# A change to a kernel

A Trainium2 kernel in raw Bass. Each change is traced through the code before it is run; then its result is given, and at the end why.

## The inputs

From the reference program:

~~~python
kernel_name = 'mk_conv_seq_d2_conv_nchw256_258f44'
~~~

The reference program's inputs, by name, type and shape:

~~~text
x: float32 [4, 256, 64, 64]
L0_conv_theta_w: float32 [128, 256]
L0_conv_theta_b: float32 [128]
L0_conv_phi_w: float32 [128, 256]
L0_conv_phi_b: float32 [128]
L0_conv_g_w: float32 [128, 256]
L0_conv_g_b: float32 [128]
L0_conv_w_w: float32 [256, 128]
L0_conv_w_b: float32 [256]
L0_conv_gamma: float32 [256]
L0_conv_beta: float32 [256]
L1_conv_theta_w: float32 [32, 256]
L1_conv_theta_b: float32 [32]
L1_conv_phi_w: float32 [32, 256]
L1_conv_phi_b: float32 [32]
L1_conv_g_w: float32 [128, 256]
L1_conv_g_b: float32 [128]
L1_conv_out_w: float32 [256, 128]
L1_conv_out_b: float32 [256]
L1_conv_gamma: float32 [1]
~~~

## The kernel

This version passes the check below. Parts that the changes do not touch are left out, as marked.

~~~python
from contextlib import ExitStack
import concourse.bass as bass
from concourse import mybir
F32 = mybir.dt.float32
F32R = mybir.dt.float32r
ALU = mybir.AluOpType
ACT = mybir.ActivationFunctionType
AX = mybir.AxisListType
P = 128
B, C, HW = 4, 256, 4096
W_IMG = 64
KT = C // P
CH = 512
NC = HW // CH
NP = B * NC
TL = CH // P
J = HW // 4
JC = J // P
D = C // 8
DV = C // 2
W1 = 2 * D + DV
PCH = CH // 4
NS = NP * TL
LEAD = 11
AHEAD = 2 * TL
LAG = 2
# ... lines 27 to 44 stand in the diff
STAGES = 7
def nonlocal_then_attention(nc, xT_in, x, wpgT, wt, wtT, wwT, ww, ew, woT, bgB, cols, eye, out):
    with ExitStack() as ctx:
        def sb(name, shape, dt=F32):
# ... lines 49 to 66 stand in the diff
        gpool = sb("gpool", [P, GPRING, PCH])
        graw = sb("graw", [P, PCH])
        gT = sb("gT", [P, 2, 2, JC, DV], F32R)
        tp = sb("tp", [2 * D, CH])
# ... lines 71 to 75 left out
        oh = sb("oh", [P, CH], F32R)
        ol = sb("ol", [P, CH], F32R)
        ostage = sb("ostage", [P, KT, CH])
# ... lines 79 to 85 stand in the diff
        nmax = sb("nmax", [P, 2, TL])
        den = sb("den", [P, 2, TL])
        lnden = sb("lnden", [P, TL])
        shift = sb("shift", [P, TL])
        shift_r = sb("shift_r", [P, TL], F32R)
# ... lines 91 to 97 stand in the diff
        scr_w = nc.dram_tensor("scr_w", [2, P, W_SET], F32)
        xin = [sem(f"xin{i}") for i in range(XRING)]
        consts = sem("consts")
        tr_hi = sem("tr_hi")
        tr_lo = sem("tr_lo")
# ... lines 103 to 106 left out
        gram_mm = sem("gram_mm")
# ... lines 108 to 117 left out
        bias_mm = sem("bias_mm")
        bias_ev = sem("bias_ev")
        w_mm = sem("w_mm")
        w_sum = sem("w_sum")
# ... lines 122 to 133 stand in the diff
        phi_pool = sem("phi_pool")
        phi_hi = sem("phi_hi")
# ... lines 136 to 139 left out
        g_mm = sem("g_mm")
        g_raw = sem("g_raw")
        g_bias = sem("g_bias")
        gt_mm = sem("gt_mm")
        gt_hi = sem("gt_hi")
        gt_lo = sem("gt_lo")
        wo_done = sem("wo_done")
# ... lines 147 to 156 left out
        sh_mm = sem("sh_mm")
        sh_ev = sem("sh_ev")
# ... lines 159 to 167 left out
        y_mm = sem("y_mm")
        y_ev = sem("y_ev")
        stored = sem("stored")
        x_v = x.rearrange("b (k p) n -> b p k n", p=P)
        xT_v = xT_in.rearrange("b (c p t) k -> b c p t k", c=NC, p=P)
        out_v = out.rearrange("b (k p) n -> b p k n", p=P)
# ... lines 174 to 180 stand in the diff
        wt_s, wwT_s, wo_s, bgB_s = cst(O_WT, 256), cst(O_WWT, 256), cst(O_WO, 256), cst(O_BGB, P)
        e_s, t1_s, vt_s, evt_s, mrep_s = (kk(mid(o, n)) for o, n in ((O_E, 512), (O_T1, 256), (O_VT, 256), (O_EVT, 256), (O_MREP, 256)))
        gb_s, mn_s, f_s, tsum_s = mid(O_GB, P), mid(O_MN, P), mid(O_F, P), mid(O_TSUM, C)
# ... lines 184 to 189 left out
        def s1_s(b):
            return mid(O_S1 + 512 * (b % 2), 512)
        def hl_s(b):
# ... lines 193 to 207 stand in the diff
            for n in range(NP):
                b, c = divmod(n, NC)
                if n >= XRING:
                    m = n - XRING
                    sp.wait_ge(tr_lo, m + 1)
                    if c in POOL_CHUNKS:
                        sp.wait_ge(acc_done, NC * (m // NC) + c + 1)
# ... lines 215 to 220 stand in the diff
                    sp.wait_ge(xs_lo, p - 1)
                sp.dma_start(xstage[:, p % 2], x_v[b, :, :, c * CH:(c + 1) * CH]).then_inc(xst[p % 2], 16)
            def save_tp(p):
                b, c = divmod(p, NC)
                sp.wait_ge(th_lo, p + 1)
                sp.dma_start(scr_theta[p, 0:D], tph[0:D].bitcast(F32)).then_inc(tp_saved, 16)
                sp.dma_start(scr_theta[p, D:2 * D], tpl[0:D].bitcast(F32)).then_inc(tp_saved, 16)
                sp.wait_ge(phi_lo, p + 1)
                sp.dma_start(scr_phi[b, 0, :, c * PCH:(c + 1) * PCH], phh[D:2 * D].bitcast(F32)).then_inc(tp_saved, 16)
                sp.dma_start(scr_phi[b, 1, :, c * PCH:(c + 1) * PCH], phl[D:2 * D].bitcast(F32)).then_inc(tp_saved, 16)
            def load_theta(m):
                if m >= TH4:
                    sp.wait_ge(e2_mm, TL * (m - TH4 + 1))
                sp.wait_ge(tp_saved, 64 * (m + 1))
                sp.dma_start(theta4[0:2 * D, m % TH4].bitcast(F32), scr_theta[m]).then_inc(th4[m % TH4], 16)
                sp.dma_start(theta4[2 * D:3 * D, m % TH4].bitcast(F32), scr_theta[m, 0:D]).then_inc(th4[m % TH4], 16)
            def load_phi(b):
                sp.wait_ge(tp_saved, 64 * NC * (b + 1))
                if b >= 2:
                    sp.wait_ge(e2_mm, TL * NC * (b - 1))
                for q in range(3):
                    sp.dma_start(phi4[D * q:D * (q + 1), b % 2].bitcast(F32), scr_phi[b, q // 2]).then_inc(ph4, 16)
            def row_shift(m):
                sp.wait_ge(sh_ev, m + 1)
                sp.dma_start(scr_shift[m], shiftT[:]).then_inc(sh_saved, 16)
                sp.wait_ge(sh_saved, 16 * (m + 1))
                sp.dma_start(theta4[3 * D:3 * D + 2, m % TH4].bitcast(F32),
                             scr_shift[m].rearrange("(h r) n -> h (r n)", h=2)).then_inc(sh_row[m % TH4], 16)
            load_x(0)
            load_x(1)
# ... lines 251 to 286 stand in the diff
            nc.gpsimd.memset(smc(S_ONE), 1.0 / HW).then_inc(ones_set, 1)
            pool.wait_ge(ones_set, 1)
            nc.gpsimd.memset(phi4[3 * D:3 * D + 2].bitcast(F32), 1.0).then_inc(one_rows, 1)
            pool.wait_ge(one_rows, 1)
            for n in range(NP):
                b, c = divmod(n, NC)
                if c == 1:
                    pool.wait_ge(xin[(n - 1) % XRING], 16 * ((n - 1) // XRING + 1))
                    pool.wait_ge(xin[n % XRING], 16 * (n // XRING + 1))
                    if b >= 2:
                        pool.wait_ge(tsum, b - 1)
                    nc.gpsimd.tensor_tensor(acc(b), xt_in[:, (n - 1) % XRING], xt_in[:, n % XRING], ALU.add).then_inc(acc_done, 2)
                elif c in POOL_CHUNKS and c > 1:
                    pool.wait_ge(xin[n % XRING], 16 * (n // XRING + 1))
                    pool.wait_ge(acc_done, NC * b + (2 if c == 3 else c if c != 6 else 5))
# ... lines 302 to 313 stand in the diff
                nc.gpsimd.tensor_scalar(tph[0:D], tp[0:D], 1.0, 1.0, ALU.mult, ALU.mult).then_inc(th_hi, 1)
            def theta_lo(p):
                pool.wait_ge(th_hi, p + 1)
                nc.gpsimd.tensor_tensor(tpl[0:D], tp[0:D], tph[0:D], ALU.subtract).then_inc(th_lo, 1)
            def bias_g(p):
                pool.wait_ge(g_raw, p + 1)
                if p >= GPRING:
                    pool.wait_ge(gt_mm, p - GPRING + 1)
                b = p // NC
                nc.gpsimd.tensor_scalar(gpool[:, p % GPRING], graw[:], smc(S_BG + b), 0.0, ALU.add, ALU.add).then_inc(g_bias, 1)
            def probs_hi(s):
                pool.wait_ge(ex2, s + 1)
                if s >= 2:
                    pool.wait_ge(pv_mm, s - 1)
# ... lines 328 to 361 stand in the diff
                    act.wait_ge(mid_ev, STAGES * (b - 2) + 1)
                for m in range(KT):
                    ins = nc.scalar.activation(kk(hl_s(b))[:, m], psum[:, 4 + 2 * (b % 2) + m, 256:512], ACT.Copy, scale=1.0 / HW)
# ... lines 365 to 398 stand in the diff
                if p >= 1:
                    act.wait_ge(th_lo, p)
# ... lines 401 to 412 stand in the diff
                if r == 0 and m >= 2:
                    act.wait_ge(ln_done, m - 1)
                nc.scalar.activation(psum[:, B_E1:B_E1 + 2], psum[:, B_E1:B_E1 + 2], ACT.Exp, bias=nmax[:, m % 2, r:r + 1],
                                     accum_out=den[:, m % 2, r:r + 1]).then_inc(ex1, 1)
                if r == TL - 1:
                    act.wait_ge(ex1, e + 1)
                    if m >= 1:
                        act.wait_ge(sh_all, m)
                    nc.scalar.activation(lnden[:], den[:, m % 2], ACT.Ln).then_inc(ln_done, 1)
            def exponent2(s):
# ... lines 423 to 425 left out
                nc.scalar.activation(expT[:, s % 2], psum[:, B_E2:B_E2 + 2], ACT.Exp).then_inc(ex2, 1)
            def attn_hi(t):
                act.wait_ge(pv_mm, TL * (t + 1))
                if t >= 1:
                    act.wait_ge(y_mm, KT * t)
                nc.scalar.copy(oh[:], psum[:, B_O]).then_inc(o_hi, 1)
            act.wait_ge(variance, 1)
            nc.scalar.activation(smc(S_RT, 2), smc(S_VAR, 2), ACT.Sqrt).then_inc(root, 1)
            nc.scalar.add_instruction(mybir.InstLoadActFuncSet(name=nc.get_next_instruction_name(), act_func_set_id=EXP_LN_SET))
            split_hi(0)
# ... lines 436 to 467 stand in the diff
                nc.tensor.matmul(o, wh, vh, start=start, stop=False)
                nc.tensor.matmul(o, wl, vh, start=False, stop=False)
                return nc.tensor.matmul(o, wh, vl, start=False, stop=stop)
            def gram(n):
                b, c = divmod(n, NC)
                pe.wait_ge(tr_lo, n + 1)
                if c == 0 and b >= 2:
# ... lines 475 to 482 stand in the diff
                o, o2 = psum[:, 2 * (i % 2)], psum[:, 2 * (i % 2) + 1]
                if i == 0:
                    pe.wait_ge(consts, 16 * N_CONST)
# ... lines 486 to 536 left out
            for m in range(KT):
                nc.tensor.transpose(psum[:, B_E1, m * P:(m + 1) * P], sw_s[:, m], ident[:])
# ... lines 539 to 550 stand in the diff
                else:
                    pe.wait_ge(w_sum, b)
# ... lines 553 to 614 stand in the diff
                if r == 0:
                    pe.wait_ge(th4[m % TH4], 32 * (m // TH4 + 1))
                    if m % NC == 0:
                        pe.wait_ge(ph4, 48 * (b + 1))
                if e >= 1:
                    pe.wait_ge(ex1, e)
                else:
                    pe.wait_ge(w_sum, B)
                for h in range(2):
                    ins = nc.tensor.matmul(psum[:, B_E1 + h], theta4[0:3 * D, m % TH4, r * P:(r + 1) * P],
                                           phi4[0:3 * D, b % 2, h * CH:(h + 1) * CH], start=True, stop=True)
                ins.then_inc(e1_mm, 1)
            def energies2(s):
# ... lines 628 to 631 left out
                if s >= 1:
# ... lines 633 to 638 stand in the diff
                ins.then_inc(e2_mm, 1)
            def attend(s):
                t, q = divmod(s, TL)
                b = t // NC
                pe.wait_ge(pt_lo, s + 1)
                if q == 0:
                    if t >= 1:
                        pe.wait_ge(o_lo, t)
                    if t % NC == 0:
                        pe.wait_ge(gt_lo, NC * (b + 1))
                for jj in range(2):
                    ins = split_product(psum[:, B_O], gT[:, b % 2, 0, 2 * q + jj], gT[:, b % 2, 1, 2 * q + jj],
# ... lines 651 to 703 stand in the diff
            steps = [0]
# ... lines 705 to 713 left out
            def pixel_sum(b):
# ... lines 715 to 718 left out
                nc.vector.tensor_reduce(tsum_s, acc(b).rearrange("p t c -> p c t"), AX.X, ALU.add).then_inc(tsum, 1)
            def image_result(b, stage):
# ... lines 721 to 726 stand in the diff
                        ts(mrep_s[:, k], ident[:], 0.0, smc(S_M + 2 * b + k), ALU.mult, ALU.add)
                    ins = tt(mid(O_E, 512), o2, s1_s(b), ALU.add)
# ... lines 729 to 744 left out
                else:
                    for m in range(KT):
                        ins = nc.vector.tensor_tensor_reduce(out=ef[:, O_JUNK + m * P:O_JUNK + (m + 1) * P], in0=o[:, m * P:(m + 1) * P],
# ... lines 748 to 758 stand in the diff
                    gram_sum(b - 1)
# ... lines 760 to 762 left out
                if c == DVE_CHUNKS[1]:
                    m = n - DVE_CHUNKS[1] + DVE_CHUNKS[0]
                    tt(dacc_s, xt_in[:, m % XRING], xt_in[:, n % XRING], ALU.add).then_inc(dacc, 1)
# ... lines 766 to 813 left out
            cp(su_s, psum[:, B_E1, 0:EW]).then_inc(su_ev, 1)
            def weight_sum(b):
                dve.wait_ge(w_mm, b + 1)
                tt(t32(b).rearrange("p (k n) -> p k n", k=KT), psum[:, B_E1:B_E1 + 2, 0:EW], ew_s, ALU.add).then_inc(w_sum, 1)
            def weight_lo(b):
                dve.wait_ge(w_hi, b + 1)
                ta, tb = kk(wmid(b, W_TA, KT * P)), kk(wmid(b, W_TB, KT * P))
# ... lines 821 to 829 stand in the diff
            then(ts(mid(O_GWO, C), wo_s, vc[:, V_G:V_G + 1], None, ALU.mult))
            then(cp(woh[:], mid(O_GWO, C)))
# ... lines 832 to 838 stand in the diff
                    dve.wait_ge(tp_saved, 64 * p)
                nc.vector.tensor_reduce(phip[D:2 * D].rearrange("p (r c) -> p r c", c=W_IMG // 2),
# ... lines 841 to 843 left out
                cp(phh[D:2 * D], phip[D:2 * D]).then_inc(phi_hi, 1)
                dve.wait_ge(phi_hi, p + 1)
                tt(phl[D:2 * D], phip[D:2 * D], phh[D:2 * D], ALU.subtract).then_inc(phi_lo, 1)
            def pool_g(p):
                dve.wait_ge(g_mm, p + 1)
# ... lines 849 to 864 stand in the diff
                if m >= 2 and r == 0:
                    dve.wait_ge(ex1, TL * (m - 1))
                    dve.wait_ge(sh_all, m - 1)
                nc.vector.tensor_reduce(nmax[:, m % 2, r:r + 1], psum[:, B_E1:B_E1 + 2], AX.XY, ALU.max, negate=True).then_inc(mx, 1)
            def make_shift(m):
                dve.wait_ge(ln_done, m + 1)
                tt(shift[:], nmax[:, m % 2], lnden[:], ALU.subtract).then_inc(sh_all, 1)
                dve.wait_ge(sh_all, m + 1)
                cp(shift_r[:], shift[:]).then_inc(sh_hi, 1)
                dve.wait_ge(sh_hi, m + 1)
                if m >= 1:
                    dve.wait_ge(sh_mm, m)
                cp(shift2[:, 0], shift_r[:])
                tt(shift2[:, 1], shift[:], shift_r[:], ALU.subtract).then_inc(sh_two, 1)
            def shift_out(m):
# ... lines 880 to 939 stand in the diff
    from concourse.bass_utils import run_bass_kernel_spmd
# ... lines 941 to 955 left out
        "wpgT": tiles(np.concatenate([a("L0_conv_phi_w"), a("L0_conv_g_w")]).T),
        "wt": a("L0_conv_theta_w"),
        "wtT": tiles(a("L0_conv_theta_w").T),
        "wwT": np.ascontiguousarray(a("L0_conv_w_w").T),
        "ww": tiles(a("L0_conv_w_w")),
        "ew": tiles(np.concatenate([np.eye(C, dtype=f), w1T], 1)),
# ... lines 962 to 975 left out
~~~

## The check

Each version is built for the chip and then run in the instruction-level simulator with its race detector on. The run must end, and the outputs must be finite and agree with the reference within bounds. A version can fail by a data race, a semaphore race, a deadlock, NaN or inf, wrong values, a read of memory that it has not written, or a refusal by the build. The simulator fills memory that was never written with NaN and refuses most reads of bytes that still belong to an earlier tile.

## Change 1, to the kernel above

~~~diff
--- before.py
+++ after.py
@@ -27,18 +27,21 @@
 BN_EPS = 1e-5
 EXP_LN_SET = 6
 XRING = 8
-X1RING = 16
-GPRING = 5
+XTR = 4
+XSR = LEAD + 2
+GPRING = 4
 TH4 = 4
-O_ACC, O_DACC, O_TSUM, O_S1, O_HL = 8192, 10240, 11264, 11520, 12544
-O_E, O_T1, O_GB, O_MN, O_VT, O_EVT, O_F, O_MREP, O_END = \
-    13568, 14080, 14336, 14464, 14592, 14848, 15104, 15232, 15488
-O_T32, O_GWO = 8192, 10240
+O_ACC, O_DACC, O_TSUM, O_S1, O_HL = 12288, 14336, 15360, 15616, 16640
+O_E, O_T1, O_GB, O_MN, O_VT, O_EVT, O_F, O_MREP, O_CST = \
+    17664, 18176, 18432, 18560, 18688, 18944, 19200, 19328, 19584
+O_T32, O_GWO = 12288, 14336
+O_WPG, O_WT, O_WTT, O_WWT, O_WW, O_EW, O_WO, O_BGB, O_END = \
+    [O_CST + o for o in (0, 512, 768, 1024, 1280, 1536, 2432, 2688, 2816)]
 O_V, O_SU, O_SW, O_JUNK = 0, 1040, 1488, 1744
-O_WPG, O_WT, O_WTT, O_WWT, O_WW, O_EW, O_WO, O_BGB, O_CEND = 0, 512, 768, 1024, 1280, 1536, 2432, 2688, 2816
 EW = C + W1
 XG = C + DV
-W_H, W_L, W_TA, W_TB, W_SET = 0, KT * XG, 2 * KT * XG, 2 * KT * XG + KT * P, 2 * KT * XG + 2 * KT * P
+W_XH, W_XL, W_GH, W_GL, W_TA, W_TB, W_SET = 0, KT * C, 2 * KT * C, 2 * KT * C + KT * DV, 2 * KT * XG, 2 * KT * XG + KT * P, 2 * KT * XG + 2 * KT * P
+W_X = W_GH
 S_M, S_TB, S_Q, S_CW, S_WB, S_CB, S_MU, S_DEV, S_VAR, S_S, S_D, S_FB, S_BT, S_BG, S_GB, S_RT, S_AM, S_ONE, S_W = \
     0, 8, 16, 24, 40, 48, 56, 58, 66, 68, 70, 78, 86, 90, 94, 96, 98, 106, 107
 V_BT, V_WB, V_GAM, V_BETA, V_BO, V_BTP, V_BG, V_G, V_BP, V_W = 0, 1, 3, 5, 7, 9, 10, 11, 12, 13
@@ -49,18 +52,18 @@
             return ctx.enter_context(nc.sbuf_tensor(name, shape, dt))
         def sem(name):
             return ctx.enter_context(nc.semaphore(name))
-        with nc.sbuf_tensor("first", [P, X1RING * KT * CH], F32) as first:
+        with nc.sbuf_tensor("first", [P, XSR * 2 * KT * CH], F32) as first:
             pass
-        x1f = sb("x1f", [P, X1RING * KT * CH])
-        x1 = x1f[:, :].rearrange("p (s k n) -> p s k n", s=X1RING, k=KT)
-        xt_in = first[:, :].rearrange("p (s t c) -> p s t c", s=X1RING, t=TL)
+        with nc.sbuf_tensor("first_r", [P, XSR * 2 * KT * CH], F32R) as first_r:
+            pass
+        xs = sb("xs", [P, XSR, 2, KT, CH], F32R)
+        xt_in = first[:, 0:XRING * KT * CH].rearrange("p (s t c) -> p s t c", s=XRING, t=TL)
         xstage = sb("xstage", [P, 2, KT, CH])
-        xsf = sb("xsf", [P, 2 * 2 * KT * CH], F32R)
-        xs = xsf[:, :].rearrange("p (a h k n) -> p a h k n", a=2, h=2, k=KT)
-        xT = xsf[:, :].rearrange("p (a t h c) -> p a t h c", a=2, t=TL, h=2)
         ef = sb("ef", [P, 2 * 2 * CH])
         expT = ef[:, :].rearrange("p (a j n) -> p a j n", a=2, j=2)
         ptf = sb("ptf", [P, 2 * 2 * 2 * CH], F32R)
+        xT_half = [m.rearrange("p (a t h c) -> p a t h c", a=2, t=TL, h=2)
+                   for m in (ptf[:, :], first_r[:, XRING * KT * CH:XRING * KT * CH + 2 * 2 * KT * CH])]
         pT = ptf[:, :].rearrange("p (a h j n) -> p a h j n", a=2, h=2, j=2)
         theta4 = sb("theta4", [P, TH4, CH], F32R)
         phi4 = sb("phi4", [P, 2, J], F32R)
@@ -79,7 +82,6 @@
         wset = sb("wset", [P, 2, W_SET], F32R)
         woh = sb("woh", [P, C], F32R)
         wol = sb("wol", [P, C], F32R)
-        cf = sb("cf", [P, O_CEND])
         ident = sb("ident", [P, P])
         sm = sb("sm", [P, S_W])
         vc = sb("vc", [P, V_W])
@@ -91,7 +93,7 @@
         shift2 = sb("shift2", [P, 2, TL])
         shiftT = sb("shiftT", [2 * TL, P])
         psum = ctx.enter_context(nc.psum_tensor("psum", [P, 8, 512], F32))
-        B_E2, B_E1, B_O, B_X1, B_TG, B_Y = 0, 2, 4, 5, 6, 7
+        B_E2, B_E1, B_O, B_TG, B_Y = 0, 2, 4, 5, 6
         scr_theta = nc.dram_tensor("scr_theta", [NP, 2 * D, CH], F32)
         scr_phi = nc.dram_tensor("scr_phi", [B, 2, D, J], F32)
         scr_shift = nc.dram_tensor("scr_shift", [NP, 2 * TL, P], F32)
@@ -122,12 +124,12 @@
         w_hi = sem("w_hi")
         w_lo = sem("w_lo")
         w_saved = sem("w_saved")
-        w_back = sem("w_back")
+        wx_back = sem("wx_back")
+        wp_back = sem("wp_back")
         xst = [sem(f"xst{i}") for i in range(2)]
         xs_hi = sem("xs_hi")
         xs_lo = sem("xs_lo")
-        x1_mm = sem("x1_mm")
-        x1_ev = sem("x1_ev")
+        xp_mm = sem("xp_mm")
         th_mm = sem("th_mm")
         th_half = sem("th_half")
         th_sum = sem("th_sum")
@@ -174,7 +176,7 @@
         def mid(off, n):
             return first[:, off:off + n]
         def cst(off, n):
-            return cf[:, off:off + n]
+            return first[:, off:off + n]
         def kk(ap):
             return ap.rearrange("p (k n) -> p k n", k=KT)
         wpg_s, wtT_s, ww_s, ew_s = kk(cst(O_WPG, 512)), kk(cst(O_WTT, 256)), kk(cst(O_WW, 256)), kk(cst(O_EW, KT * EW))
@@ -193,15 +195,28 @@
             return mid(O_HL + 512 * (b % 2), 512)
         def t32(b):
             return mid(O_T32 + KT * EW * (b % 2), KT * EW)
+        def xT(n):
+            return xT_half[n % XTR // 2][:, n % 2]
         def smc(off, n=1, parts=P):
             return sm[0:parts, off:off + n]
         def wmid(b, off, n):
             if b < 2:
                 return wset[:, b, off:off + n]
             return ptf[:, (b - 2) * W_SET + off:(b - 2) * W_SET + off + n]
-        N_CONST = 10
+        const_loads = ((ident[:], eye), (vc[:], cols), (cst(O_WPG, 512), wpgT), (cst(O_WTT, 256), wtT), (cst(O_BGB, P), bgB),
+                       (cst(O_WT, 256), wt), (cst(O_WWT, 256), wwT), (cst(O_WW, 256), ww), (cst(O_EW, KT * EW), ew),
+                       (cst(O_WO, 256), woT))
+        N_CONST = len(const_loads)
         POOL_CHUNKS = (0, 1, 3, 4, 6, 7)
         DVE_CHUNKS = (2, 5)
+        def theta_bank(p):
+            return B_TG if p >= LEAD else B_E2 + p % 2
+        def g_bank(p):
+            return B_TG if p >= LEAD else B_Y + p % 2
+        def early(p):
+            first = NC + 1
+            each = AHEAD // (LEAD - first)
+            return range(each * (p - first), each * (p - first + 1)) if p >= first else range(0)
         block = ctx.enter_context(nc.Block())
         @block.sync
         def _(sp):
@@ -215,6 +230,8 @@
                     else:
                         sp.wait_ge(dacc, m // NC + 1)
                 sp.dma_start(xt_in[:, n % XRING], xT_v[b, c]).then_inc(xin[n % XRING], 16)
+                if n >= 2 and n - 2 < N_CONST:
+                    sp.dma_start(*const_loads[n - 2]).then_inc(consts, 16)
             def load_x(p):
                 b, c = divmod(p, NC)
                 if p >= 2:
@@ -251,36 +268,39 @@
             for p in range(LEAD):
                 load_x(p + 2)
                 save_tp(p)
+                if p == NC - 1:
+                    load_phi(0)
+                    for m in range(3):
+                        load_theta(m)
                 if p == 5:
                     sp.wait_ge(w_lo, B)
                     sp.dma_start(scr_w.rearrange("a p n -> p a n"),
                                  ptf[:, 0:2 * W_SET].bitcast(F32).rearrange("p (a n) -> p a n", a=2)).then_inc(w_saved, 16)
-            load_phi(0)
-            for m in range(3):
-                load_theta(m)
             row_shift(0)
             for t in range(NP + 2):
                 p = t + LEAD
+                if t >= 2:
+                    b, c = divmod(t - 2, NC)
+                    sp.wait_ge(y_ev, KT * (t - 1))
+                    sp.dma_start(out_v[b, :, :, c * CH:(c + 1) * CH], ostage[:]).then_inc(stored, 16)
                 if p + 2 < NP:
                     load_x(p + 2)
                 if t + 3 < NP:
                     if (t + 3) % NC == 0:
                         load_phi((t + 3) // NC)
                     load_theta(t + 3)
+                for b in (2, 3):
+                    if t == (0 if b == 2 else NC * (b - 1) - LEAD + 1):
+                        sp.wait_ge(w_saved, 16)
+                        sp.wait_ge(g_mm, NC * (b - 1))
+                        sp.dma_start(wset[:, b % 2, W_X:W_SET].bitcast(F32), scr_w[b - 2, :, W_X:W_SET]).then_inc(wp_back, 16)
+                    if t == NC * (b - 1) + 1:
+                        sp.wait_ge(xp_mm, KT * NC * (b - 1))
+                        sp.dma_start(wset[:, b % 2, 0:W_X].bitcast(F32), scr_w[b - 2, :, 0:W_X]).then_inc(wx_back, 16)
                 if t + 1 < NP:
                     row_shift(t + 1)
                 if p < NP:
                     save_tp(p)
-                for b in (2, 3):
-                    if t == (0 if b == 2 else NC * (b - 1) - LEAD + 1):
-                        sp.wait_ge(w_saved, 16)
-                        sp.wait_ge(g_mm, NC * (b - 1))
-                        sp.wait_ge(x1_mm, KT * NC * (b - 1))
-                        sp.dma_start(wset[:, b % 2].bitcast(F32), scr_w[b - 2]).then_inc(w_back, 16)
-                if 1 <= t <= NP:
-                    b, c = divmod(t - 1, NC)
-                    sp.wait_ge(y_ev, KT * t)
-                    sp.dma_start(out_v[b, :, :, c * CH:(c + 1) * CH], ostage[:]).then_inc(stored, 16)
             sp.wait_ge(stored, 16 * NP)
         @block.gpsimd
         def _(pool):
@@ -302,12 +322,13 @@
                     nc.gpsimd.tensor_tensor(acc(b), acc(b), xt_in[:, n % XRING], ALU.add).then_inc(acc_done, 2 if c - 1 in DVE_CHUNKS else 1)
             def split_hi(p):
                 pool.wait_ge(xst[p % 2], 16 * (p // 2 + 1))
-                pool.wait_ge(g_mm, p - 1)
-                pool.wait_ge(x1_mm, KT * (p - 1))
-                nc.gpsimd.tensor_scalar(xs[:, p % 2, 0], xstage[:, p % 2], 1.0, 1.0, ALU.mult, ALU.mult).then_inc(xs_hi, 1)
+                if p >= XSR:
+                    pool.wait_ge(xp_mm, KT * (p - XSR + 1))
+                nc.gpsimd.tensor_scalar(xs[:, p % XSR, 0], xstage[:, p % 2], 1.0, 1.0, ALU.mult, ALU.mult).then_inc(xs_hi, 1)
             def split_lo(p):
                 pool.wait_ge(xs_hi, p + 1)
-                nc.gpsimd.tensor_tensor(xs[:, p % 2, 1], xstage[:, p % 2], xs[:, p % 2, 0], ALU.subtract).then_inc(xs_lo, 1)
+                pool.wait_ge(xs_lo, p)
+                nc.gpsimd.tensor_tensor(xs[:, p % XSR, 1], xstage[:, p % 2], xs[:, p % XSR, 0], ALU.subtract).then_inc(xs_lo, 1)
             def theta_hi(p):
                 pool.wait_ge(th_sum, p + 1)
                 pool.wait_ge(tp_saved, 64 * p)
@@ -328,34 +349,26 @@
                 if s == 0:
                     pool.wait_ge(w_saved, 16)
                 nc.gpsimd.tensor_scalar(pT[:, s % 2, 0], expT[:, s % 2], 1.0, 1.0, ALU.mult, ALU.mult).then_inc(pt_hi, 1)
-            split_lo(0)
             for p in range(LEAD):
-                if p + 1 < LEAD:
-                    split_lo(p + 1)
-                else:
-                    split_hi(p + 1)
-                    split_lo(p + 1)
                 theta_lo(p)
                 bias_g(p)
+            split_hi(LEAD)
+            split_lo(LEAD)
             for s in range(NS):
                 t, q = divmod(s, TL)
                 p = t + LEAD
                 probs_hi(s)
-                if q == 0 and p + 1 < NP:
+                if q == 0 and 1 <= t and p - 1 < NP:
+                    bias_g(p - 1)
+                if q == 2 and p + 1 < NP:
                     split_hi(p + 1)
-                if q == 1 and p + 1 < NP:
-                    split_lo(p + 1)
-                if q == 2 and p < NP:
+                if q == 3 and p < NP:
                     theta_hi(p)
                     theta_lo(p)
-                if q == 3 and p < NP:
-                    bias_g(p)
+                if q == 3 and p + 1 < NP:
+                    split_lo(p + 1)
         @block.scalar
         def _(act):
-            for dst, src in ((ident[:], eye), (cst(O_WPG, 512), wpgT), (cst(O_WT, 256), wt), (cst(O_WTT, 256), wtT),
-                             (cst(O_WWT, 256), wwT), (cst(O_WW, 256), ww), (cst(O_EW, KT * EW), ew), (cst(O_WO, 256), woT),
-                             (cst(O_BGB, P), bgB), (vc[:], cols)):
-                act.dma_start(dst, src).then_inc(consts, 16)
             def gram_out(b):
                 act.wait_ge(gram_mm, NC * (b + 1))
                 if b >= 2:
@@ -365,34 +378,32 @@
                 ins.then_inc(gram_hl, 1)
             for n in range(NP):
                 act.wait_ge(xin[n % XRING], 16 * (n // XRING + 1))
-                if n >= 2:
-                    act.wait_ge(gram_mm, n - 1)
-                nc.scalar.copy(xT[:, n % 2, :, 0], xt_in[:, n % XRING]).then_inc(tr_hi, 1)
+                if n >= XTR:
+                    act.wait_ge(gram_mm, n - XTR + 1)
+                nc.scalar.copy(xT(n)[:, :, 0], xt_in[:, n % XRING]).then_inc(tr_hi, 1)
                 if n % NC == 0 and n > 0:
                     gram_out(n // NC - 1)
             gram_out(B - 1)
             def split_hi(p):
                 act.wait_ge(xst[p % 2], 16 * (p // 2 + 1))
-                if p >= 2:
-                    act.wait_ge(g_mm, p - 1)
-                    act.wait_ge(x1_mm, KT * (p - 1))
-                else:
+                if p < 2:
                     act.wait_ge(gram_mm, NP)
-                nc.scalar.copy(xs[:, p % 2, 0], xstage[:, p % 2]).then_inc(xs_hi, 1)
+                if p == 6:
+                    act.wait_ge(w_lo, B)
+                    act.wait_ge(wo_done, 1)
+                nc.scalar.copy(xs[:, p % XSR, 0], xstage[:, p % 2]).then_inc(xs_hi, 1)
             def theta_hi(p):
                 act.wait_ge(th_sum, p + 1)
                 if p >= 1:
                     act.wait_ge(tp_saved, 64 * p)
                 nc.scalar.copy(tph[0:D], tp[0:D]).then_inc(th_hi, 1)
-            def x1_out(p, m):
-                b = p // NC
-                act.wait_ge(x1_mm, KT * p + m + 1)
-                if p >= X1RING:
-                    act.wait_ge(y_ev, KT * (p - X1RING) + KT)
-                if p == 8 and m == 0:
-                    act.wait_ge(w_lo, B)
-                nc.scalar.activation(x1[:, p % X1RING, m], psum[:, B_X1], ACT.Identity,
-                                     bias=smc(S_FB + 2 * b + m)).then_inc(x1_ev, 1)
+            def y_out(t, m):
+                b = t // NC
+                act.wait_ge(y_mm, KT * t + m + 1)
+                if m == 0 and t >= 1:
+                    act.wait_ge(stored, 16 * t)
+                nc.scalar.activation(ostage[:, m], psum[:, B_Y + m], ACT.Identity,
+                                     bias=smc(S_FB + 2 * b + m)).then_inc(y_ev, 1)
             def theta_out(p):
                 b = p // NC
                 act.wait_ge(th_mm, p + 1)
@@ -401,12 +412,13 @@
                     act.wait_ge(phi_pool, p)
                 else:
                     act.wait_ge(bias_ev, 1)
-                nc.scalar.activation(tp[:], psum[0:2 * D, B_TG], ACT.Identity,
+                nc.scalar.activation(tp[:], psum[0:2 * D, theta_bank(p)], ACT.Identity,
                                      bias=smc(S_BT + b, 1, 2 * D)).then_inc(th_half, 1)
             def weight_hi(b):
                 act.wait_ge(w_sum, b + 1)
                 nc.scalar.copy(kk(wmid(b, W_TA, KT * P))[:, :, 0:2 * D], kk(t32(b))[:, :, XG:EW])
-                nc.scalar.copy(kk(wmid(b, W_H, KT * XG)), kk(t32(b))[:, :, 0:XG]).then_inc(w_hi, 1)
+                nc.scalar.copy(kk(wmid(b, W_GH, KT * DV)), kk(t32(b))[:, :, C:XG])
+                nc.scalar.copy(kk(wmid(b, W_XH, KT * C)), kk(t32(b))[:, :, 0:C]).then_inc(w_hi, 1)
             def exponent1(e):
                 m, r = divmod(e, TL)
                 act.wait_ge(mx, e + 1)
@@ -436,32 +448,29 @@
             weight_hi(0)
             split_hi(1)
             for p in range(LEAD):
-                x1_out(p, 0)
                 if 1 <= p < B:
                     weight_hi(p)
                 theta_out(p)
                 theta_hi(p)
-                x1_out(p, 1)
                 if p + 2 < LEAD:
                     split_hi(p + 2)
-            for e in range(AHEAD - 1):
-                exponent1(e)
-            for s in range(NS + LAG + 1):
+                for e in early(p):
+                    exponent1(e)
+            for s in range(NS + LAG + 4):
                 t, q = divmod(s, TL)
                 p = t + LEAD
                 if s < NS:
                     exponent2(s)
-                if s + AHEAD - 1 < NS:
-                    exponent1(s + AHEAD - 1)
-                if q == 1 and t >= 1:
+                if q == 1 and 1 <= t <= NP:
                     attn_hi(t - 1)
-                if p < NP:
-                    if q == 0:
-                        x1_out(p, 0)
-                    if q == 1:
-                        theta_out(p)
-                    if q == 3:
-                        x1_out(p, 1)
+                if s + AHEAD < NS:
+                    exponent1(s + AHEAD)
+                if q == 2 and p < NP:
+                    theta_out(p)
+                if q == 3 and 1 <= t <= NP:
+                    y_out(t - 1, 0)
+                if q == 0 and 2 <= t <= NP + 1:
+                    y_out(t - 2, 1)
         @block.tensor
         def _(pe):
             def split_product(o, wh, wl, vh, vl, start, stop):
@@ -475,8 +484,8 @@
                     pe.wait_ge(gram_ev, b - 1)
                 for t in range(TL):
                     for m in range(KT):
-                        ins = nc.tensor.matmul(psum[:, 4 + 2 * (b % 2) + m], xT[:, n % 2, t, 0, m * P:(m + 1) * P],
-                                               xT[:, n % 2, t], start=(c == 0 and t == 0), stop=(c == NC - 1 and t == TL - 1))
+                        ins = nc.tensor.matmul(psum[:, 4 + 2 * (b % 2) + m], xT(n)[:, t, 0, m * P:(m + 1) * P],
+                                               xT(n)[:, t], start=(c == 0 and t == 0), stop=(c == NC - 1 and t == TL - 1))
                 ins.then_inc(gram_mm, 1)
             def image_product(b, stage):
                 i = STAGES * b + stage
@@ -539,12 +548,13 @@
             for m in range(KT):
                 ins = nc.tensor.matmul(psum[:, B_E1, C:EW], sw_s[:, m], ew_s[:, m, C:EW], start=(m == 0), stop=(m == KT - 1))
             ins.then_inc(su_mm, 1)
-            for b in range(B):
+            def bias_product():
+                d_v = smc(S_D, 2 * B).rearrange("p (b m) -> p b m", m=2)
                 for m in range(KT):
-                    nc.tensor.matmul(psum[0:2 * D, B_Y, b:b + 1], ew_s[:, m, XG:EW], smc(S_D + 2 * b + m), start=(m == 0), stop=(m == KT - 1))
+                    nc.tensor.matmul(psum[0:2 * D, B_Y, 0:B], ew_s[:, m, XG:EW], d_v[:, :, m], start=(m == 0), stop=(m == KT - 1))
                 for m in range(KT):
-                    ins = nc.tensor.matmul(psum[:, B_Y, B + b:B + b + 1], ew_s[:, m, C:XG], smc(S_D + 2 * b + m), start=(m == 0), stop=(m == KT - 1))
-            ins.then_inc(bias_mm, 1)
+                    ins = nc.tensor.matmul(psum[:, B_Y, B:2 * B], ew_s[:, m, C:XG], d_v[:, :, m], start=(m == 0), stop=(m == KT - 1))
+                ins.then_inc(bias_mm, 1)
             def weight_product(b):
                 if b == 0:
                     pe.wait_ge(su_ev, 1)
@@ -553,62 +563,53 @@
                 for m in range(KT):
                     ins = nc.tensor.matmul(psum[:, B_E1 + m, 0:EW], v_s(b)[:, m * P:(m + 1) * P], su_s, start=True, stop=True)
                 ins.then_inc(w_mm, 1)
-            def weights(b, part, k, lo, hi):
-                return wset[:, b % 2, part + k * XG + lo:part + k * XG + hi]
-            def ready(p):
+            def project_theta(p, shifts=0):
+                b = p // NC
                 pe.wait_ge(xs_lo, p + 1)
                 if p % NC == 0:
-                    b = p // NC
                     if b < 2:
                         pe.wait_ge(w_lo, b + 1)
                     else:
-                        pe.wait_ge(w_back, 16 * (b - 1))
-            def project_x1(p, m):
-                b = p // NC
-                if m == 0:
-                    ready(p)
-                if KT * p + m >= 1:
-                    pe.wait_ge(x1_ev, KT * p + m)
+                        pe.wait_ge(wp_back, 16 * (b - 1))
+                if p >= LEAD:
+                    pe.wait_ge(sh_ev, shifts)
+                elif p >= 2:
+                    pe.wait_ge(th_sum, p - 1)
+                o, w, x = psum[:, theta_bank(p)], wset[:, b % 2], xs[:, p % XSR]
                 for k in range(KT):
-                    ins = split_product(psum[:, B_X1], weights(b, W_H, k, m * P, (m + 1) * P), weights(b, W_L, k, m * P, (m + 1) * P),
-                                        xs[:, p % 2, 0, k], xs[:, p % 2, 1, k], k == 0, k == KT - 1)
-                ins.then_inc(x1_mm, 1)
-            def project_theta(p):
-                b = p // NC
-                if p >= 1:
-                    pe.wait_ge(g_raw, p)
-                for k in range(KT):
-                    nc.tensor.matmul(psum[:, B_TG], wset[:, b % 2, W_TA + k * P:W_TA + (k + 1) * P],
-                                     xs[:, p % 2, 0, k], start=(k == 0), stop=False)
-                    ins = nc.tensor.matmul(psum[:, B_TG], wset[:, b % 2, W_TB + k * P:W_TB + (k + 1) * P], xs[:, p % 2, 1, k],
-                                           start=False, stop=(k == KT - 1))
+                    nc.tensor.matmul(o, w[:, W_TA + k * P:W_TA + (k + 1) * P], x[:, 0, k], start=(k == 0), stop=False)
+                    ins = nc.tensor.matmul(o, w[:, W_TB + k * P:W_TB + (k + 1) * P], x[:, 1, k], start=False, stop=(k == KT - 1))
                 ins.then_inc(th_mm, 1)
             def project_g(p):
                 b = p // NC
-                pe.wait_ge(th_sum, p + 1)
+                if p >= LEAD:
+                    pe.wait_ge(th_sum, p + 1)
+                elif p >= 2:
+                    pe.wait_ge(g_raw, p - 1)
+                elif p == 0:
+                    pe.wait_ge(bias_ev, 1)
+                o, w, x = psum[:, g_bank(p)], wset[:, b % 2], xs[:, p % XSR]
                 for k in range(KT):
-                    ins = split_product(psum[:, B_TG], weights(b, W_H, k, C, XG), weights(b, W_L, k, C, XG),
-                                        xs[:, p % 2, 0, k], xs[:, p % 2, 1, k], k == 0, k == KT - 1)
+                    ins = split_product(o, w[:, W_GH + k * DV:W_GH + (k + 1) * DV], w[:, W_GL + k * DV:W_GL + (k + 1) * DV],
+                                        x[:, 0, k], x[:, 1, k], k == 0, k == KT - 1)
                 ins.then_inc(g_mm, 1)
-            def turn_g(p, outs, shifts):
+            def turn_g(p, gs, shifts):
                 pe.wait_ge(g_bias, p + 1)
                 if p >= 1:
                     pe.wait_ge(gt_lo, p)
-                else:
-                    pe.wait_ge(bias_ev, 1)
-                if outs > 0:
-                    pe.wait_ge(y_ev, outs)
+                if gs > 0:
+                    pe.wait_ge(g_raw, gs)
                 if shifts > 0:
                     pe.wait_ge(sh_ev, shifts)
-                nc.tensor.transpose(psum[:, B_Y, 0:P], gpool[:, p % GPRING], ident[:]).then_inc(gt_mm, 1)
-            def turned(t):
-                return min(t + NC, NP)
-            def turn_shift(m, outs, gs):
+                nc.tensor.transpose(psum[:, B_TG, 0:P], gpool[:, p % GPRING], ident[:]).then_inc(gt_mm, 1)
+            def turn_shift(m, turned, gs):
                 pe.wait_ge(sh_two, m + 1)
-                pe.wait_ge(gt_lo, gs)
-                if outs > 0:
-                    pe.wait_ge(y_ev, outs)
-                nc.tensor.transpose(psum[0:2 * TL, B_Y, 0:P], shift2[:].rearrange("p h r -> p (h r)"), ident[:]).then_inc(sh_mm, 1)
+                pe.wait_ge(gt_lo, turned)
+                if gs > 0:
+                    pe.wait_ge(g_raw, gs)
+                if m >= 1:
+                    pe.wait_ge(sh_ev, m)
+                nc.tensor.transpose(psum[0:2 * TL, B_TG, 0:P], shift2[:].rearrange("p h r -> p (h r)"), ident[:]).then_inc(sh_mm, 1)
             def energies1(e):
                 m, r = divmod(e, TL)
                 b = m // NC
@@ -633,6 +634,7 @@
                     pe.wait_ge(ex2, s)
                 else:
                     pe.wait_ge(one_rows, 1)
+                    pe.wait_ge(th_sum, LEAD)
                 for jj in range(2):
                     ins = nc.tensor.matmul(psum[:, B_E2 + jj], phi4[0:3 * D + 2, b % 2, (2 * q + jj) * P:(2 * q + jj + 1) * P],
                                            theta4[0:3 * D + 2, t % TH4], start=True, stop=True)
@@ -651,53 +653,63 @@
                                         pT[:, s % 2, 0, jj], pT[:, s % 2, 1, jj],
                                         q == 0 and jj == 0, q == TL - 1 and jj == 1)
                 ins.then_inc(pv_mm, 1)
+            def x1_part(t, m):
+                b = t // NC
+                if t % NC == 0 and m == 0:
+                    if b < 2:
+                        pe.wait_ge(w_lo, b + 1)
+                    else:
+                        pe.wait_ge(wx_back, 16 * (b - 1))
+                if t >= 1:
+                    pe.wait_ge(y_ev, KT * (t - 1) + m + 1)
+                elif m == 0:
+                    pe.wait_ge(g_raw, LEAD)
+                w, x = wset[:, b % 2], xs[:, t % XSR]
+                for k in range(KT):
+                    cols = slice(k * C + m * P, k * C + (m + 1) * P)
+                    ins = split_product(psum[:, B_Y + m], w[:, W_XH:W_XL][:, cols], w[:, W_XL:W_GH][:, cols],
+                                        x[:, 0, k], x[:, 1, k], k == 0, False)
+                ins.then_inc(xp_mm, 1)
             def convolve(t, m):
                 pe.wait_ge(o_lo, t + 1)
-                if KT * t + m >= 1:
-                    pe.wait_ge(y_ev, KT * t + m)
-                pe.wait_ge(gt_lo, turned(t + 1))
-                pe.wait_ge(sh_ev, min(t + 3, NP))
                 if t == 0 and m == 0:
                     pe.wait_ge(wo_done, 1)
-                split_product(psum[:, B_Y], woh[:, m * P:(m + 1) * P], wol[:, m * P:(m + 1) * P], oh[:], ol[:],
-                              True, True).then_inc(y_mm, 1)
+                split_product(psum[:, B_Y + m], woh[:, m * P:(m + 1) * P], wol[:, m * P:(m + 1) * P], oh[:], ol[:],
+                              False, True).then_inc(y_mm, 1)
             weight_product(0)
+            bias_product()
             for p in range(LEAD):
-                project_x1(p, 0)
+                project_theta(p)
                 if 1 <= p < B:
                     weight_product(p)
-                project_theta(p)
-                project_x1(p, 1)
                 project_g(p)
                 if 1 <= p <= NC:
                     turn_g(p - 1, 0, 0)
-            for e in range(AHEAD):
-                energies1(e)
-                if e == TL + 1:
-                    turn_shift(0, 0, NC)
+                for e in early(p):
+                    energies1(e)
+                if p == LEAD - 1:
+                    turn_shift(0, NC, 0)
             for s in range(NS + LAG + 3):
                 t, q = divmod(s, TL)
                 p = t + LEAD
                 if s < NS:
                     energies2(s)
+                if q == 0 and 1 <= t and t + NC - 1 < NP:
+                    turn_g(t + NC - 1, min(p, NP), t + 1)
+                if q == 1 and t + 1 < NP:
+                    turn_shift(t + 1, min(t + NC, NP), min(p, NP))
+                if q in (0, 1) and 1 <= t <= NP:
+                    x1_part(t - 1, q)
                 if LAG <= s < NS + LAG:
                     attend(s - LAG)
-                if q == 0 and p < NP:
-                    project_x1(p, 0)
-                if q == 1 and t + 1 < NP:
-                    turn_shift(t + 1, KT * max(t - 1, 0), turned(t))
-                if q == 1 and p < NP:
-                    project_theta(p)
+                if q == 2 and p < NP:
+                    project_theta(p, t + 2)
+                if s + AHEAD < NS:
+                    energies1(s + AHEAD)
                 if q in (2, 3) and 1 <= t <= NP:
                     convolve(t - 1, q - 2)
-                if s + AHEAD < NS:
-                    energies1(s + AHEAD)
-                if q == 2 and p < NP:
+                if q == 3 and p < NP:
                     project_g(p)
-                if q == 3 and p < NP:
-                    project_x1(p, 1)
-                if q == 3 and t + NC < NP:
-                    turn_g(t + NC, KT * t, min(t + 2, NP))
         @block.vector
         def _(dve):
             tt, ts, stt, cp = nc.vector.tensor_tensor, nc.vector.tensor_scalar, nc.vector.scalar_tensor_tensor, nc.vector.tensor_copy
@@ -721,6 +733,8 @@
                 i = STAGES * b + stage
                 o, o2 = psum[:, 2 * (i % 2)], psum[:, 2 * (i % 2) + 1]
                 dve.wait_ge(mid_mm, i + 1)
+                if i == 0:
+                    dve.wait_ge(consts, 16 * N_CONST)
                 if stage == 0:
                     then(cp(smc(S_M + 2 * b, 2), o[:, 0:2]))
                     for k in range(KT):
@@ -748,11 +762,10 @@
                                                              in1=ww_s[:, m], scale=1.0, scalar=0.0, op0=ALU.mult, op1=ALU.add,
                                                              accum_out=smc(S_Q + 2 * b + m))
                 ins.then_inc(mid_ev, 1)
-            dve.wait_ge(consts, 16 * N_CONST)
             for n in range(NP):
                 b, c = divmod(n, NC)
                 dve.wait_ge(tr_hi, n + 1)
-                tt(xT[:, n % 2, :, 1], xt_in[:, n % XRING], xT[:, n % 2, :, 0], ALU.subtract).then_inc(tr_lo, 1)
+                tt(xT(n)[:, :, 1], xt_in[:, n % XRING], xT(n)[:, :, 0], ALU.subtract).then_inc(tr_lo, 1)
                 if b >= 1 and c == 0:
                     if b >= 2:
                         image_result(b - 2, STAGES - 1)
@@ -821,9 +834,14 @@
                 ts(tb[:, :, 0:2 * D], kk(ident[:]), 0.0, None, ALU.mult)
                 cp(tb[:, :, 2 * D:4 * D], kk(t32(b))[:, :, XG:EW])
                 tt(ta[:, :, 2 * D:4 * D], kk(t32(b))[:, :, XG:EW], ta[:, :, 0:2 * D], ALU.subtract)
-                tt(kk(wmid(b, W_L, KT * XG)), kk(t32(b))[:, :, 0:XG], kk(wmid(b, W_H, KT * XG)), ALU.subtract).then_inc(w_lo, 1)
+                tt(kk(wmid(b, W_GL, KT * DV)), kk(t32(b))[:, :, C:XG], kk(wmid(b, W_GH, KT * DV)), ALU.subtract)
+                tt(kk(wmid(b, W_XL, KT * C)), kk(t32(b))[:, :, 0:C], kk(wmid(b, W_XH, KT * C)), ALU.subtract).then_inc(w_lo, 1)
+            def split_x(p):
+                dve.wait_ge(xs_hi, p + 1)
+                tt(xs[:, p % XSR, 1], xstage[:, p % 2], xs[:, p % XSR, 0], ALU.subtract).then_inc(xs_lo, 1)
             weight_sum(0)
             weight_lo(0)
+            split_x(0)
             dve.wait_ge(bias_mm, 1)
             ts(smc(S_BT, B, 2 * D), psum[0:2 * D, B_Y, 0:B], vc[0:2 * D, V_BTP:V_BTP + 1], None, ALU.add)
             ts(smc(S_BG, B), psum[:, B_Y, B:2 * B], vc[:, V_BG:V_BG + 1], None, ALU.add).then_inc(bias_ev, 1)
@@ -832,7 +850,7 @@
             tt(wol[:], mid(O_GWO, C), woh[:], ALU.subtract).then_inc(wo_done, 1)
             def theta_sum(p):
                 dve.wait_ge(th_half, p + 1)
-                tt(tp[:], psum[2 * D:4 * D, B_TG], tp[:], ALU.add).then_inc(th_sum, 1)
+                tt(tp[:], psum[2 * D:4 * D, theta_bank(p)], tp[:], ALU.add).then_inc(th_sum, 1)
             def phi_out(p):
                 dve.wait_ge(th_sum, p + 1)
                 if p >= 1:
@@ -849,16 +867,16 @@
                 if p >= 1:
                     dve.wait_ge(g_bias, p)
                 nc.vector.tensor_reduce(graw[:].rearrange("p (r c) -> p r c", c=W_IMG // 2),
-                                        psum[:, B_TG].rearrange("p (r i c j) -> p r c i j", i=2, j=2, c=W_IMG // 2),
+                                        psum[:, g_bank(p)].rearrange("p (r i c j) -> p r c i j", i=2, j=2, c=W_IMG // 2),
                                         AX.XY, ALU.max).then_inc(g_raw, 1)
             def split_g(p):
                 b, c = divmod(p, NC)
                 dve.wait_ge(gt_mm, p + 1)
                 if b >= 2:
                     dve.wait_ge(pv_mm, TL * NC * (b - 1))
-                cp(gT[:, b % 2, 0, c], psum[:, B_Y, 0:P]).then_inc(gt_hi, 1)
+                cp(gT[:, b % 2, 0, c], psum[:, B_TG, 0:P]).then_inc(gt_hi, 1)
                 dve.wait_ge(gt_hi, p + 1)
-                tt(gT[:, b % 2, 1, c], psum[:, B_Y, 0:P], gT[:, b % 2, 0, c], ALU.subtract).then_inc(gt_lo, 1)
+                tt(gT[:, b % 2, 1, c], psum[:, B_TG, 0:P], gT[:, b % 2, 0, c], ALU.subtract).then_inc(gt_lo, 1)
             def row_max(e):
                 m, r = divmod(e, TL)
                 dve.wait_ge(e1_mm, e + 1)
@@ -880,60 +898,50 @@
                 dve.wait_ge(sh_mm, m + 1)
                 if m >= 1:
                     dve.wait_ge(sh_saved, 16 * m)
-                cp(shiftT[:], psum[0:2 * TL, B_Y, 0:P]).then_inc(sh_ev, 1)
+                cp(shiftT[:], psum[0:2 * TL, B_TG, 0:P]).then_inc(sh_ev, 1)
             def probs_lo(s):
                 dve.wait_ge(pt_hi, s + 1)
                 tt(pT[:, s % 2, 1], expT[:, s % 2], pT[:, s % 2, 0], ALU.subtract).then_inc(pt_lo, 1)
             def attn_lo(t):
                 dve.wait_ge(o_hi, t + 1)
                 tt(ol[:], psum[:, B_O], oh[:], ALU.subtract).then_inc(o_lo, 1)
-            def add_x1(t, m):
-                dve.wait_ge(y_mm, KT * t + m + 1)
-                dve.wait_ge(x1_ev, KT * t + m + 1)
-                if m == 0 and t >= 1:
-                    dve.wait_ge(stored, 16 * t)
-                tt(ostage[:, m], psum[:, B_Y], x1[:, t % X1RING, m], ALU.add).then_inc(y_ev, 1)
             for p in range(LEAD):
                 if 1 <= p < B:
                     weight_sum(p)
                 theta_sum(p)
+                if p + 1 < LEAD:
+                    split_x(p + 1)
                 phi_out(p)
                 if 1 <= p < B:
                     weight_lo(p)
                 pool_g(p)
                 if 1 <= p <= NC:
                     split_g(p - 1)
-            for e in range(AHEAD):
-                row_max(e)
-                if e == TL + 1:
+                for e in early(p):
+                    row_max(e)
+                if p == LEAD - 1:
                     make_shift(0)
-                if e == TL + 2:
                     shift_out(0)
             for s in range(NS + LAG + 2):
                 t, q = divmod(s, TL)
                 p = t + LEAD
+                if q == 0 and t + 1 < NP:
+                    make_shift(t + 1)
+                if q == 0 and 1 <= t and t + NC - 1 < NP:
+                    split_g(t + NC - 1)
                 if 1 <= s <= NS:
                     probs_lo(s - 1)
-                if q == 0 and t >= 1 and t - 1 + NC < NP:
-                    split_g(t - 1 + NC)
                 if q == 1 and t + 1 < NP:
                     shift_out(t + 1)
-                if q == 1 and 1 <= t:
+                if q == 2 and 1 <= t <= NP:
                     attn_lo(t - 1)
-                if q == 2 and p < NP:
-                    theta_sum(p)
-                if q == 2 and 1 <= t:
-                    add_x1(t - 1, 0)
-                if q == 3 and p < NP:
-                    pool_g(p)
                 if s + AHEAD < NS:
                     row_max(s + AHEAD)
                 if q == 2 and p < NP:
+                    theta_sum(p)
+                if q == 3 and p < NP:
                     phi_out(p)
-                if q == 3 and 1 <= t:
-                    add_x1(t - 1, 1)
-                if q == 0 and t + 1 < NP:
-                    make_shift(t + 1)
+                    pool_g(p)
 def kernel(**inputs):
     import numpy as np
     import concourse.bacc as bacc
~~~

### Trace

1. The hunks, in order.
- Constants: XTR=4, XSR=13, GPRING 5→4, offsets moved, weight set split into X and G/theta parts.
- Buffers: `x1f`, `xsf` and `cf` go. `first`, `first_r` and `xs` share one range.
- Banks: B_TG=5, B_Y=6 (and 7), B_X1 gone.
- Semaphores: `w_back` becomes `wx_back` and `wp_back`; `x1_mm` becomes `xp_mm`.
- Helpers: `xT(n)`, `const_loads`, `theta_bank`, `g_bank`, `early`.
- SP: constants, early phi/theta loads, store of t-2, two reloads of `wset`.
- Pool, ACT, PE, DVE: splits moved, x1 accumulated in PSUM, `y_out` on ACT, loop slots reordered.

2. Space. `xs` is 13·2048·4 = 106496 bytes. The others are xstage 8192, ef 8192, ptf 16384, theta4 8192, phi4 8192, gpool 2048, graw 512, gT 16384, tp 2048, oh/ol 4096, ostage 4096, wset 16384, woh/wol 2048, ident 512, sm and vc 480, and small ones about 656. These total 204912. Lines 71-75 are left out; tph, tpl, phip, phh and phl at their used widths make about 5632, giving 210544. The Trainium skill's SBUF page gives about 208 KiB usable, 212992. It fits by about 2.4 KiB, subject to the unseen lines.

3. Aliasing in `xs`. A slot is 2048 words. Slots 0-3 cover `xt_in` (0..8191), slots 4-5 the second xT half (8192..12287), slot 6 T32, slot 7 GWO, and slots 9-10 the constants up to 22400. Can slot 0 be overwritten early? `split_hi(0)` follows the variance wait and `gram_mm, NP`. Slot 6 waits `w_lo, B` and `wo_done, 1`, after the last reads of T32, `ew_s` and `wo_s`. Closed.

4. Constants. SP issues ten at n=2..11. PE and DVE wait for 160 at i==0. Loading n=11 needs `tr_lo` 4 and `acc_done` 4 and, behind the load of n=10, `dacc` 1, all available before image 0 blocks PE. No cycle.

5. xT ring. `xT_half[n % XTR // 2][:, n % 2]` gives four slots, and ACT waits `gram_mm, n - XTR + 1`. At n=4 that is 1, so slot 0 has been read. Closed.

6. Early banks. Theta uses 0/1 with `th_sum, p - 1`; g uses 6/7 with `g_raw, p - 1`, and g(0) waits `bias_ev` for bank 6. `energies2(0)` waits `th_sum, LEAD`. `x1_part(0,0)` waits `g_raw, LEAD`. `bias_product` has a [P,4] operand of stride 2, its two groups finish one after the other. Closed.

7. Bank 5 in the main loop. t=1: turn_g(8) waits g_raw 12 and sh_ev 2; turn_shift(2) waits gt_lo 9; theta(12) waits sh_ev 3; g(12) waits th_sum 13. t=24: turn_g(31) waits g_raw 32 and sh_ev 25. Each write follows the previous reader. Closed.

8. Banks 6/7. `x1_part(t,m)` starts with `k == 0` and ends without stop; `convolve` passes `False, True`, so it adds. The PSUM page says a write without first_mm adds where the bit is set, and the x1 part set those bits. Reuse waits `y_ev, KT*(t-1)+m+1`. `y_out` adds FB once, as the removed `x1_out` did. Values agree.

9. Rings. xs: `xp_mm, KT*(p-12)` at p=13 asks 2, that is x1_part(0,1), and PE ran theta(0) and g(0) earlier. gpool: bias_g(10) needs gt_mm 7, and the prelude issues 8. bias_g(12) at t=2 needs 9, given by turn_g(8) at t=1. Closed.

10. Deadlock. `early(9)` is 0..3 and `early(10)` is 4..7. exponent1(7) waits sh_all 1 from make_shift(0), which needs only ln_done 1. At (t,2) Pool's split_hi waits x1_part(t-1,1), PE (t,1), which waits y_out(t-2,1), ACT (t,0), which waits convolve(t-2,1), PE (t-1,3). `y_out(t-1,0)` waits the store of t-2, SP t. No cycle. Tail: attn_lo(31) at s=130 < 132, convolve(31,1) at 131 < 133, y_out(31,1) at 132 < 134.

11. Shared increments on `xs_hi` and `xs_lo`. ACT/DVE serve 0..10, Pool 11 on. Pool's bias_g(10) waits g_raw 11, which comes after xs_lo 11. Ordered.

12. `wp_back`. The b=2 DMA is issued at SP t=0, the b=3 DMA at t=6. PE waits 16 before theta(16) at t=5. Can the second DMA help meet that wait? SP at t=5 runs save_tp(16), which waits `th_lo, 17`, reached only after theta(16) passed its wait. The second DMA is ordered after the wait. Closed.

13. `wx_back`. `if t == NC * (b - 1) + 1` gives SP t=9 for b=2 and t=17 for b=3. The b=3 issue waits `xp_mm, KT * NC * (b - 1)` = 32, which is x1_part(15,1) at PE (16,1). PE waits `wx_back, 16` in x1_part(16,0), at PE (17,0), later than that. Does another SP wait supply the missing order?
- store(15): y_ev 32, from y_out(15,1), fed by convolve(15,1) at PE (16,3).
- load_x(30): xs_lo 29, from Pool (16,3).
- load_theta(20): e2_mm 68, PE (16,3), and tp_saved 64·21.
- save_tp(27), SP t=16: theta(27), PE (16,2).
None needs x1_part(16,0), and nobody else waits on `wx_back` before it.

14. So the second DMA's 16 increments can be posted before PE's wait for 16 is passed, and SP has never observed the first DMA complete. The DMA page says completion is not FIFO per issuing engine, and that two DMAs in flight on one semaphore can fill each other's counts. The wait for 16 can be met by either DMA's increments. The second writes `wset[:, 1]`, while x1_part(16) reads `wset[:, 0]`, so the wait then proves nothing about its data. In time the first DMA has about eight iterations' head start, so values would likely be right; the order is still absent.

15. Weighing. Space, aliasing, banks, rings and tail counts close. Step 12's split is ordered through save_tp(16), whereas the X split has no such path. The forecast is a semaphore race on `wx_back` around t=17. The remaining doubt is whether the detector judges by order or by observed timing.

Verdict before the run: it fails with a semaphore race (chance of passing: 30 in 100).

### Result

The version passed the check.

## Why change 1 passed

A near version deadlocked:

~~~text
DeadlockException: Deadlock detected!
simulate(): machine quiescent with 8 timeline(s) still parked — deadlock:
  Core 0: DVE waits for PE, PE waits for DVE.
  Core 0: DVE is stuck at I-7413 (TensorCopy, kernel.py:877): pv_mm (Sem180) is 31 and must be >= 32. PE I-4347 (Matmult, kernel.py:479) would add 1, but comes 13 instructions after I-4332, where PE is stuck; 96 more instructions would add to it.
  Core 0: PE is stuck at I-4332 (EventSemaphore, just before kernel.py:612): gt_lo (Sem154) is 16 and must be >= 17. DVE I-7415 (TensorTensor, kernel.py:879) would add 1, but comes 1 instruction after I-7413, where DVE is stuck; 15 more instructions would add to it.
[cut]
~~~

From that version to this one:

~~~diff
--- before.py
+++ after.py
@@ -695,8 +695,8 @@
                 if s < NS:
                     energies2(s)
-                if q == 0 and t + NC < NP:
-                    turn_g(t + NC, min(p, NP), t + 1)
+                if q == 0 and 1 <= t and t + NC - 1 < NP:
+                    turn_g(t + NC - 1, min(p, NP), t + 1)
                 if q == 1 and t + 1 < NP:
-                    turn_shift(t + 1, min(t + NC + 1, NP), min(p, NP))
+                    turn_shift(t + 1, min(t + NC, NP), min(p, NP))
                 if q in (0, 1) and 1 <= t <= NP:
                     x1_part(t - 1, q)
@@ -928,6 +928,6 @@
                 if q == 0 and t + 1 < NP:
                     make_shift(t + 1)
-                if q == 0 and t + NC < NP:
-                    split_g(t + NC)
+                if q == 0 and 1 <= t and t + NC - 1 < NP:
+                    split_g(t + NC - 1)
                 if 1 <= s <= NS:
                     probs_lo(s - 1)
~~~

The easiest place to break is the first reuse of a `gT` half. `split_g(16)` has b=2 and runs `dve.wait_ge(pv_mm, TL * NC * (b - 1))`, a wait for 32, so it needs `attend(31)`.

In the near version DVE called `split_g(t + NC)` at t=8, s=32. PE had issued `attend(30)` there, giving `pv_mm` 31. At s=33 `turn_shift(9, ...)` waited for `gt_lo` 17, ahead of `attend(31)` in the same trip. That is the printed cycle: `pv_mm` 31 of 32, `gt_lo` 16 of 17. DVE also stood before `probs_lo(31)`, which `attend(31)` needs through `pt_lo` 32.

This version uses `turn_g(t + NC - 1, ...)`, `split_g(t + NC - 1)` and `min(t + NC, NP)`. Tile 16 moves to t=9, s=36. By then `probs_lo(31)` (s=32) and `attend(31)` (s=33) are behind, and `turn_shift(9)` asks for only 16. Tile 23 is turned at t=16, s=64, before `attend(64)` at s=66 wants `gt_lo` 24.

The rule comes from the code and the message: on in-order streams, a wait must not need work placed behind a wait that depends on it.

On a chip. No chip run of this version is shown, and a pass in the simulator leaves that open.

The trace in hindsight. The forecast was wrong. Step 13 failed at "None needs x1_part(16,0)". It traced `y_ev` 32 only back to `convolve(15,1)` and ignored what precedes `y_out(15,1)` on ACT.

At s=68 ACT first runs `exponent1(76)`, which waits `mx` 77. `row_max(76)` waits `e1_mm` 77. PE issues `energies1(76)` at s=68, after `x1_part(16,0)` has passed `pe.wait_ge(wx_back, 16 * (b - 1))`. SP waits `y_ev` 32 for the store of tile 15 before it issues the b=3 reload. So the second DMA is ordered after PE's wait, and step 14's overlap cannot occur; the skill page's warning about a shared semaphore does not apply. Step 14's claim that SP never observed the first DMA complete, and step 15's that the X split has no ordering path, fall with it: the path runs through `y_ev` 32.

Step 10 said "No cycle" without visiting `split_g`'s `pv_mm` wait against `turn_shift`'s `gt_lo` wait, where the near version deadlocked. Step 7 stopped at t=1 and t=24 and missed t=9.

To carry over. Before calling two DMAs on one semaphore unordered, follow each wait of the issuing queue back through everything earlier on the incrementing engine's stream. When a software pipeline is shifted, run the trip where a double buffer is first reused, here tile 16, against the waits placed ahead of its reader.
